# A change to a kernel

A Trainium2 kernel in raw Bass. Each change is traced through the code before it is run; then its result is given, and at the end why.

## The inputs

From the reference program:

~~~python
kernel_name = 'mk_cond_resid_d4_seqx_r8_8c8696'
~~~

The reference program's inputs, by name, type and shape:

~~~text
x: float32 [8, 256, 128]
cond_8: float32 [8, 8]
L0_cond_weight: float32 [8, 128, 128]
L0_cond_mask: float32 [128, 128]
L0_cond_bias: float32 [128]
L1_cond_W_base: float32 [128, 128]
L1_cond_b_base: float32 [128]
L1_cond_As: float32 [8, 16, 128]
L1_cond_Bs: float32 [8, 128, 16]
L2_cond_skill_gate: float32 [8, 128, 512]
L2_cond_skill_up: float32 [8, 128, 512]
L2_cond_skill_down: float32 [8, 512, 128]
L2_cond_shared_gate: float32 [128, 512]
L2_cond_shared_up: float32 [128, 512]
L2_cond_shared_down: float32 [512, 128]
L3_cond_W_up: float32 [8, 256, 128]
L3_cond_b_up: float32 [8, 256]
L3_cond_W_gate: float32 [8, 256, 128]
L3_cond_b_gate: float32 [8, 256]
L3_cond_W_down: float32 [8, 128, 256]
L3_cond_b_down: float32 [8, 128]
~~~

## The kernel

This version passes the check below. Lines that stand in the diff are not repeated here, as marked.

~~~python
from contextlib import ExitStack
import numpy as np
import concourse.bass as bass
from concourse import mybir
F32 = mybir.dt.float32
F32R = mybir.dt.float32r
I32 = mybir.dt.int32
ALU = mybir.AluOpType
ACT = mybir.ActivationFunctionType
AX_X = mybir.AxisListType.X
P = 128
B, S, D = 8, 256, 128
E = 8
RANK = 16
LORA_SCALE = 32.0 / RANK
I_MOE = 512
H_L3 = 256
TOKENS = B * S
PAIR = 2 * S
PAIRS = B // 2
SLAB = 3 * 256
SLAB_GU = 512
HALVES = I_MOE // 256
SLABS_EXPERTS = E * HALVES
SLABS_L3 = E
SHARED_AT = (SLABS_EXPERTS + SLABS_L3) * SLAB
SLABS = SLABS_EXPERTS + SLABS_L3 + HALVES
MOE_LAYER_SCALE = 1.0 / 12
TBLK = D // RANK
UNITS_SHARED = PAIRS * 4
UNITS_ROUTED = B * 4
PREPS = UNITS_ROUTED + B
R0 = UNITS_SHARED
T0 = UNITS_SHARED + UNITS_ROUTED
W_SLOTS = 4
DMA = 16
C_BLOCK = 0
C_DELTA = C_BLOCK + E
C_RANK = C_DELTA + RANK
C_IDENT = C_RANK + E
C_COLS = C_IDENT + P
def build(nc, xT, cond, consts, w_l0, lin, vecs, slabs, outT):
    with ExitStack() as ctx:
        def sb(name, shape, dt=F32):
            return ctx.enter_context(nc.sbuf_tensor(name, shape, dt))
        def bank(name):
            return ctx.enter_context(nc.psum_tensor(name, [P, 512], F32))
        def sem(name):
            return ctx.enter_context(nc.semaphore(name))
        w_all = sb("w_all", [P, SLABS * SLAB])
        x_in = sb("x_in", [P, TOKENS])
        cond_sb = sb("cond_sb", [P, B, E])
        const_sb = sb("const_sb", [P, C_COLS])
        w_l0_sb = sb("w_l0_sb", [P, TBLK, P])
        lin_sb = sb("lin_sb", [P, 4, P])
        vec_sb = sb("vec_sb", [P, 2 + 5 * E])
        block_of = const_sb[:, C_BLOCK:C_BLOCK + E]
        delta = const_sb[:, C_DELTA:C_DELTA + RANK]
        rank_e = const_sb[:, C_RANK:C_RANK + E]
        ident = const_sb[:, C_IDENT:C_IDENT + P]
        mask, lora_a, lora_bT, w_baseT = (lin_sb[:, k, :] for k in range(4))
        bias_l0, bias_l1 = vec_sb[:, 0:1], vec_sb[:, 1:2]
        bias_l3 = vec_sb[:, 2:].rearrange("p (k e) -> p k e", e=E)
        cond_blk = sb("cond_blk", [P, B, E])
        cond_row = sb("cond_row", [P, B])
        y_diag = sb("y_diag", [P, B, RANK])
        lora_bw = sb("lora_bw", [P, B, P])
        base_i = sb("base_i", [P, P])
        w0_b = sb("w0_b", [P, B, P])
        r1_b = sb("r1_b", [P, B, P])
        m_b = sb("m_b", [P, B, P])
        c_b = sb("c_b", [P, B])
        x_res = sb("x_res", [P, TOKENS])
        x_hi = sb("x_hi", [P, TOKENS], F32R)
        x_lo = sb("x_lo", [P, TOKENS], F32R)
        top1 = sb("top1", [P, B])
        shifted = sb("shifted", [P, B, E])
        expd = sb("expd", [P, B, E])
        exp_sum = sb("exp_sum", [P, B])
        probs = sb("probs", [P, B, E])
        hit = sb("hit", [P, 2, B, E])
        key = sb("key", [P, B, E])
        first = sb("first", [P, 2, B])
        one_hot = sb("one_hot", [P, 2, B, E])
        rest = sb("rest", [P, B, E])
        top2 = sb("top2", [P, B])
        picked = sb("picked", [P, 2, B, E])
        w_pick = sb("w_pick", [P, 2, B])
        w_sum = sb("w_sum", [P, B])
        w_norm = sb("w_norm", [P, 2, B])
        w_part = sb("w_part", [P, 2, B])
        w_route = sb("w_route", [P, 2 * B])
        slab_at = sb("slab_at", [1, PREPS], I32)
        bias_prod = sb("bias_prod", [P, 5, B, E])
        bias_b = sb("bias_b", [P, 5, B])
        sh_hi = sb("sh_hi", [P, HALVES * SLAB], F32R)
        sh_lo = sb("sh_lo", [P, HALVES * SLAB], F32R)
        w_hi = sb("w_hi", [P, W_SLOTS, SLAB], F32R)
        w_lo = sb("w_lo", [P, W_SLOTS, SLAB], F32R)
        h_act = sb("h_act", [P, 2, 512])
        h_full = sb("h_full", [P, 2, 512])
        h_hi = sb("h_hi", [P, 2, 512], F32R)
        h_lo = sb("h_lo", [P, 2, 512], F32R)
        gate_ps = [bank("gate0"), bank("gate1")]
# ... lines 105 to 112 stand in the diff
        w0_sum, lora_sum = sem("w0_sum"), sem("lora_sum")
        w0_ready, r1_ready = sem("w0_ready"), sem("r1_ready")
        m_sum, m_ready = sem("m_sum"), sem("m_ready")
        c_sum, c_ready = sem("c_sum"), sem("c_ready")
        x2_sum, x2_ready, x2_hi, x2_lo = sem("x2_sum"), sem("x2_ready"), sem("x2_hi"), sem("x2_lo")
        shift_ready, exp_ready, table_ready = sem("shift_ready"), sem("exp_ready"), sem("table_ready")
        sh_hi_ready, sh_lo_ready = sem("sh_hi_ready"), sem("sh_lo_ready")
        gate_ready, up_ready = sem("gate_ready"), sem("up_ready")
        act_done, prod_done = sem("act_done"), sem("prod_done")
        h_hi_done, h_lo_done = sem("h_hi_done"), sem("h_lo_done")
        down_done, acc_read = sem("down_done"), sem("acc_read")
        gu_hi_done, gu_lo_done = sem("gu_hi_done"), sem("gu_lo_done")
        wd_hi_done, wd_lo_done = sem("wd_hi_done"), sem("wd_lo_done")
        x3_hi, x3_lo = sem("x3_hi"), sem("x3_lo")
        block = ctx.enter_context(nc.Block())
        def rows(ap, b):
            return ap.unsqueeze(1).to_broadcast([P, b, ap.shape[-1]])
# ... lines 130 to 139 stand in the diff
                at = slice(e * HALVES * SLAB, (e + 1) * HALVES * SLAB)
                sp.dma_start(w_all[:, at], slabs[:, at]).then_inc(d_experts, DMA)
            for e in range(0, E, 2):
                at = slice((SLABS_EXPERTS + e) * SLAB, (SLABS_EXPERTS + e + 2) * SLAB)
                sp.dma_start(w_all[:, at], slabs[:, at]).then_inc(d_l3, DMA)
            for b in range(B):
                sp.wait_ge(acc_read, PAIRS + B + b + 1)
                sp.dma_start(outT[:, b * S:(b + 1) * S], x_in[:, b * S:(b + 1) * S]).then_inc(d_out, DMA)
            sp.wait_ge(d_out, B * DMA)
        @block.tensor
        def _(pe):
            def mm(out, lhsT, rhs, start, stop):
                return nc.tensor.matmul(out, lhsT, rhs, start=start, stop=stop)
            def split_product(out, a_hi, a_lo, b_hi, b_lo, start=True, stop=True):
                mm(out, a_hi, b_hi, start, False)
# ... lines 155 to 190 stand in the diff
                if not first_use:
                    pe.wait_ge(act_done, u - 1)
                    pe.wait_ge(prod_done, u - 1)
            def shared_up(p, c, first_use=False):
                u = 4 * p + c
                banks_free(u, first_use)
                at = (c // 2) * SLAB + (c % 2) * P
                tok = bass.ds(p * PAIR, PAIR)
                for out, off, done in ((gate_ps[c % 2], 0, gate_ready), (up_ps[c % 2], 256, up_ready)):
                    w = slice(at + off, at + off + P)
                    split_product(out[:], sh_hi[:, w], sh_lo[:, w], x_hi[:, tok], x_lo[:, tok]).then_inc(done, 1)
            def hidden_split(u):
                pe.wait_ge(h_hi_done, u + 1)
                pe.wait_ge(h_lo_done, u + 1)
            def shared_down(p, c, first_use=False):
                u = 4 * p + c
                hidden_split(u)
                if c == 0 and not first_use:
                    pe.wait_ge(acc_read, p)
                at = (c // 2) * SLAB + SLAB_GU + (c % 2) * P
                w = slice(at, at + P)
                split_product(acc_ps[0][:], sh_hi[:, w], sh_lo[:, w], h_hi[:, c % 2, :], h_lo[:, c % 2, :],
                              c == 0, c == 3).then_inc(down_done, 1)
            def slab_up(u, q, slot, b):
                banks_free(u, False)
                pe.wait_ge(gu_hi_done, q + 1)
                pe.wait_ge(gu_lo_done, q + 1)
                tok = bass.ds(b * S, S)
                for out, off, done in ((gate_ps[slot % 2], 0, gate_ready), (up_ps[slot % 2], 256, up_ready)):
                    for c in range(2):
                        w = slice(off + c * P, off + (c + 1) * P)
                        last = split_product(out[:, c * S:(c + 1) * S], w_hi[:, slot, w], w_lo[:, slot, w],
                                             x_hi[:, tok], x_lo[:, tok])
                    last.then_inc(done, 1)
            def slab_down(u, q, slot, acc, start, stop):
                hidden_split(u)
                pe.wait_ge(wd_hi_done, q + 1)
                pe.wait_ge(wd_lo_done, q + 1)
                for c in range(2):
                    w = slice(SLAB_GU + c * P, SLAB_GU + (c + 1) * P)
                    h = slice(c * S, (c + 1) * S)
                    last = split_product(acc[:, 0:S], w_hi[:, slot, w], w_lo[:, slot, w],
                                         h_hi[:, slot % 2, h], h_lo[:, slot % 2, h],
                                         start and c == 0, stop and c == 1)
                last.then_inc(down_done, 1)
            def routed_down(b, j):
# ... lines 237 to 251 stand in the diff
            for j in range(4):
                slab_up(R0 + j, j, j, 0)
                if j < 2:
                    shared_down(PAIRS - 1, j + 2)
                else:
                    routed_down(0, j - 2)
            with pe.Fori(1, B) as b:
                for j in range(4):
                    slab_up(R0 + 4 * b + j, 4 * b + j, j, b)
                    routed_down(b if j >= 2 else b - 1, (j + 2) % 4)
            def l3_down(t):
                pe.wait_ge(acc_read, PAIRS + B + t - 1 if t else PAIRS + B)
                slab_down(T0 + t, UNITS_ROUTED + t, t % 4, acc_ps[t % 2], True, True)
            for t in range(B):
                pe.wait_ge(x3_hi, t + 1)
                pe.wait_ge(x3_lo, t + 1)
                slab_up(T0 + t, UNITS_ROUTED + t, t % 4, t)
                if t < 2:
                    routed_down(B - 1, t + 2)
                else:
                    l3_down(t - 2)
            l3_down(B - 2)
# ... lines 274 to 279 stand in the diff
            for k in range(HALVES):
# ... lines 281 to 290 stand in the diff
                    act.wait_ge(prod_done, u - 1)
                nc.scalar.activation(h_act[:, k, :], gate_ps[k][:], ACT.Gelu_apprx_tanh).then_inc(act_done, 1)
            def round_h(u, k):
                act.wait_ge(prod_done, u + 1)
                if not (isinstance(u, int) and u < 2):
                    act.wait_ge(down_done, u - 1)
                nc.scalar.activation(h_hi[:, k, :], h_full[:, k, :], ACT.Copy).then_inc(h_hi_done, 1)
            def round_gate_up(q):
                slot = q % 4 if isinstance(q, int) else q[1]
                q = q if isinstance(q, int) else q[0]
                at = act.value_load(slab_at[0:1, bass.ds(q, 1)], min_val=0, max_val=SHARED_AT - SLAB)
                if not (isinstance(q, int) and q < 4):
                    act.wait_ge(up_ready, q + R0 - 3)
                nc.scalar.activation(w_hi[:, slot, 0:SLAB_GU], w_all[:, bass.ds(at, SLAB_GU)],
                                     ACT.Copy).then_inc(gu_hi_done, 1)
            def round_down(q):
                slot = q % 4 if isinstance(q, int) else q[1]
                q = q if isinstance(q, int) else q[0]
                at = act.value_load(slab_at[0:1, bass.ds(q, 1)], min_val=0, max_val=SHARED_AT - SLAB)
                if not (isinstance(q, int) and q < 4):
                    act.wait_ge(down_done, q + R0 - 3)
                nc.scalar.activation(w_hi[:, slot, SLAB_GU:], w_all[:, bass.ds(at + SLAB_GU, SLAB - SLAB_GU)],
                                     ACT.Copy).then_inc(wd_hi_done, 1)
            def round_x3(b):
                act.wait_ge(acc_read, PAIRS + b + 1)
                at = bass.ds(b * S, S)
# ... lines 317 to 322 stand in the diff
                for c in range(4):
                    round_h(4 * p + c - 1, (c - 1) % 2)
                    gelu(4 * p + c, c % 2)
            act.wait_ge(table_ready, 1)
            act.wait_ge(d_experts, E * DMA)
            for c in range(4):
                u = 4 * (PAIRS - 1) + c
                round_h(u - 1, (u - 1) % 2)
                gelu(u, u % 2)
                if c >= 1:
                    round_gate_up(c - 1)
                if c == 3:
                    round_down(0)
            def routed_batch(b, static):
                for j in range(4):
                    u = R0 + 4 * b + j
                    round_h(u - 1, (j - 1) % 2)
                    gelu(u, j % 2)
                    round_gate_up(4 * b + j + 3 if static else (4 * b + j + 3, (j + 3) % 4))
                    round_down(4 * b + j + 1 if static else (4 * b + j + 1, (j + 1) % 4))
                    if j == 2 and not static:
                        round_x3(b - 1)
            routed_batch(0, True)
            act.wait_ge(d_l3, E // 2 * DMA)
            with act.Fori(1, B) as b:
                routed_batch(b, False)
            for t in range(B):
                u = T0 + t
                round_h(u - 1, (u - 1) % 2)
                act.wait_ge(gate_ready, u + 1)
                act.wait_ge(prod_done, u - 1)
                for c in range(2):
                    last = nc.scalar.activation(h_act[:, t % 2, c * S:(c + 1) * S],
                                                gate_ps[t % 2][:, c * S:(c + 1) * S], ACT.Silu,
                                                bias=bias_b[:, c, t:t + 1])
                last.then_inc(act_done, 1)
                if UNITS_ROUTED + t + 3 < PREPS:
                    round_gate_up(UNITS_ROUTED + t + 3)
                if UNITS_ROUTED + t + 1 < PREPS:
                    round_down(UNITS_ROUTED + t + 1)
# ... lines 363 to 368 stand in the diff
            steps = [0]
            def then(ins):
                steps[0] += 1
                ins.then_inc(dve_step, 1)
# ... lines 373 to 378 stand in the diff
            V.tensor_tensor(y_diag[:], cond_row[:].unsqueeze(2).to_broadcast([P, B, RANK]),
# ... lines 380 to 389 stand in the diff
                kk = slice(4 * k, 4 * k + 4)
                V.tensor_tensor(
                    w0_b[:].rearrange("o b (k t) -> o k b t", t=RANK)[:, kk],
                    spare[k][:].rearrange("o (k b t) -> o k b t", k=4, t=RANK),
                    mask.rearrange("o (k t) -> o k t", t=RANK)[:, kk].unsqueeze(2).to_broadcast([P, 4, B, RANK]),
                    ALU.mult).then_inc(w0_ready, 1)
            for k in range(2):
# ... lines 397 to 465 stand in the diff
                    dve.wait_ge(down_done, u - 1)
                V.tensor_tensor(h_lo[:, k, :], h_full[:, k, :], h_hi[:, k, :].bitcast(F32),
                                ALU.subtract).then_inc(h_lo_done, 1)
            def product(u, k, weight=None):
                dve.wait_ge(act_done, u + 1)
                dve.wait_ge(up_ready, u + 1)
                if weight is None:
                    ins = V.tensor_tensor(h_full[:, k, :], h_act[:, k, :], up_ps[k][:], ALU.mult)
                else:
                    ins = V.scalar_tensor_tensor(h_full[:, k, :], h_act[:, k, :], weight, up_ps[k][:],
                                                 ALU.mult, ALU.mult)
                ins.then_inc(prod_done, 1)
            def add_acc(at, n, down):
                dve.wait_ge(down_done, down)
                V.tensor_tensor(x_res[:, bass.ds(at, n)], acc_ps[0][:, 0:n], x_res[:, bass.ds(at, n)],
                                ALU.add).then_inc(acc_read, 1)
            def lo_gate_up(q, slot):
                at = dve.value_load(slab_at[0:1, bass.ds(q, 1)], min_val=0, max_val=SHARED_AT - SLAB)
# ... lines 484 to 504 stand in the diff
                    lo_h(u - 1, (c - 1) % 2)
                    if c == 1:
                        add_acc((p - 1) * PAIR, PAIR, 4 * p)
# ... lines 508 to 515 stand in the diff
            dve.wait_ge(d_experts, E * DMA)
            shared_pair(PAIRS - 1, True)
            def routed_batch(b, start):
                for j in range(4):
                    u = R0 + 4 * b + j
                    lo_h(u - 1, (j - 1) % 2)
                    if j == 1:
                        if start:
                            add_acc((PAIRS - 1) * PAIR, PAIR, R0)
                        else:
# ... lines 526 to 534 stand in the diff
                routed_batch(b, False)
            def finish(t):
                dve.wait_ge(down_done, T0 + t + 1)
                at = slice(t * S, (t + 1) * S)
                V.scalar_tensor_tensor(x_in[:, at], acc_ps[t % 2][:, 0:S], bias_b[:, 4, t:t + 1], x_res[:, at],
                                       ALU.add, ALU.add).then_inc(acc_read, 1)
            for t in range(B):
                u = T0 + t
                lo_h(u - 1, (u - 1) % 2)
                if t == 1:
                    add_acc((B - 1) * S, S, T0)
                if t >= 2:
                    finish(t - 2)
                dve.wait_ge(act_done, u + 1)
                dve.wait_ge(up_ready, u + 1)
                for c in range(2):
                    at = slice(c * S, (c + 1) * S)
                    last = V.scalar_tensor_tensor(h_full[:, t % 2, at], up_ps[t % 2][:, at],
                                                  bias_b[:, 2 + c, t:t + 1], h_act[:, t % 2, at],
                                                  ALU.add, ALU.mult)
# ... lines 555 to 564 stand in the diff
def constants():
    p = np.arange(P)
    c = np.zeros((P, C_COLS), np.float32)
    c[:, C_BLOCK:C_BLOCK + E] = p[:, None] // RANK == np.arange(E)
    c[:, C_DELTA:C_DELTA + RANK] = p[:, None] % RANK == np.arange(RANK)
    c[:, C_RANK:C_RANK + E] = E - np.arange(E)
    c[:, C_IDENT:] = np.eye(P)
    return c
def kernel(x, cond_8, L0_cond_weight, L0_cond_mask, L0_cond_bias, L1_cond_W_base, L1_cond_b_base,
           L1_cond_As, L1_cond_Bs, L2_cond_skill_gate, L2_cond_skill_up, L2_cond_skill_down,
           L2_cond_shared_gate, L2_cond_shared_up, L2_cond_shared_down, L3_cond_W_up, L3_cond_b_up,
           L3_cond_W_gate, L3_cond_b_gate, L3_cond_W_down, L3_cond_b_down):
    import concourse.bacc as bacc
    from concourse.bass_utils import run_bass_kernel_spmd
    a = np.asarray
    cat = np.concatenate
    def moe_slabs(gate, up, down):
        n = gate.shape[0]
        cols = [w.reshape(n, D, HALVES, 256).transpose(1, 0, 2, 3) for w in (gate, up)]
        rows = down.reshape(n, HALVES, 2, P, D).transpose(3, 0, 1, 2, 4).reshape(P, n, HALVES, 2 * D)
        return cat([*cols, rows], axis=3).reshape(P, n * HALVES * SLAB)
    up3, gate3 = (a(w).transpose(2, 0, 1) for w in (L3_cond_W_up, L3_cond_W_gate))
    down3 = a(L3_cond_W_down).transpose(2, 0, 1).reshape(2, P, E, D).transpose(1, 2, 0, 3).reshape(P, E, 2 * D)
    slabs = cat([
        moe_slabs(a(L2_cond_skill_gate), a(L2_cond_skill_up), a(L2_cond_skill_down)),
        cat([up3, gate3, down3], axis=2).reshape(P, E * SLAB),
        moe_slabs(a(L2_cond_shared_gate)[None], a(L2_cond_shared_up)[None], a(L2_cond_shared_down)[None]),
    ], axis=1)
    w_l0 = a(L0_cond_weight).reshape(E, D, TBLK, RANK).transpose(0, 3, 2, 1).reshape(P, TBLK, D)
    lin = np.stack([a(L0_cond_mask), a(L1_cond_As).reshape(P, D),
                    a(L1_cond_Bs).transpose(0, 2, 1).reshape(P, D), a(L1_cond_W_base).T], axis=1)
    chunks = [a(v).reshape(E, 2, P).transpose(2, 1, 0).reshape(P, 2 * E) for v in (L3_cond_b_up, L3_cond_b_gate)]
    vecs = cat([a(L0_cond_bias)[:, None], a(L1_cond_b_base)[:, None], *chunks, a(L3_cond_b_down).T], axis=1)
    data = {
        "xT": a(x).transpose(2, 0, 1).reshape(P, TOKENS), "cond": a(cond_8), "consts": constants(),
        "w_l0": w_l0, "lin": lin, "vecs": vecs, "slabs": slabs,
    }
    data = {k: np.ascontiguousarray(v) for k, v in data.items()}
    nc = bacc.Bacc("TRN2", target_bir_lowering=False, num_devices=1)
    args = {k: nc.dram_tensor(k, v.shape, F32, kind="ExternalInput").ap() for k, v in data.items()}
    outT = nc.dram_tensor("outT", (P, TOKENS), F32, kind="ExternalOutput").ap()
    build(nc, outT=outT, **args)
    r = run_bass_kernel_spmd(nc, [data], core_ids=[0])
    got = r.results[0]["outT"]
    return np.ascontiguousarray(got.reshape(P, B, S).transpose(1, 2, 0))
~~~

## The check

Each version is built for the chip and then run in the instruction-level simulator with its race detector on. The run must end, and the outputs must be finite and agree with the reference within bounds. A version can fail by a data race, a semaphore race, a deadlock, NaN or inf, wrong values, a read of memory that it has not written, or a refusal by the build. The simulator fills memory that was never written with NaN and refuses most reads of bytes that still belong to an earlier tile.

## Change 1, to the kernel above

~~~diff
--- before.py
+++ after.py
@@ -105,8 +105,8 @@
         up_ps = [bank("up0"), bank("up1")]
         acc_ps = [bank("acc0"), bank("acc1")]
         spare = [bank("spare0"), bank("spare1")]
-        d_small, d_lin, d_x, d_shared, d_experts, d_l3 = (
-            sem(n) for n in ("d_small", "d_lin", "d_x", "d_shared", "d_experts", "d_l3"))
+        d_small, d_lin, d_w_l0, d_x, d_shared, d_experts, d_l3 = (
+            sem(n) for n in ("d_small", "d_lin", "d_w_l0", "d_x", "d_shared", "d_experts", "d_l3"))
         d_out = sem("d_out")
         dve_step = sem("dve_step")
         y_ready, bw_ready = sem("y_ready"), sem("bw_ready")
@@ -130,10 +130,8 @@
         @block.sync
         def _(sp):
             sp.dma_start(cond_sb[:, :, :], cond.unsqueeze(0).to_broadcast([P, B, E])).then_inc(d_small, DMA)
-            sp.dma_start(const_sb[:, :], consts).then_inc(d_small, DMA)
-            sp.dma_start(vec_sb[:, :], vecs).then_inc(d_small, DMA)
-            sp.dma_start(w_l0_sb[:, :, :], w_l0).then_inc(d_lin, DMA)
             sp.dma_start(lin_sb[:, :, :], lin).then_inc(d_lin, DMA)
+            sp.dma_start(w_l0_sb[:, :, :], w_l0).then_inc(d_w_l0, DMA)
             sp.dma_start(x_in[:, :], xT).then_inc(d_x, DMA)
             sp.dma_start(w_all[:, SHARED_AT:], slabs[:, SHARED_AT:]).then_inc(d_shared, DMA)
             for e in range(E):
@@ -155,36 +153,35 @@
                 mm(out, a_lo, b_hi, False, False)
                 return mm(out, a_hi, b_lo, False, stop)
             pe.wait_ge(y_ready, 1)
-            pe.wait_ge(d_lin, 2 * DMA)
+            pe.wait_ge(d_w_l0, DMA)
             for k in range(TBLK):
                 at = (k % 4) * P
                 last = mm(spare[k // 4][:, at:at + P], w_l0_sb[:, k, :],
                           y_diag[:].rearrange("p b t -> p (b t)"), True, True)
                 if k % 4 == 3:
                     last.then_inc(w0_sum, 1)
-            pe.wait_ge(bw_ready, 1)
             for k in range(2):
+                pe.wait_ge(bw_ready, k + 1)
                 mm(gate_ps[k][:], lora_a, lora_bw[:, 4 * k:4 * k + 4, :].rearrange("p b o -> p (b o)"),
                    True, True).then_inc(lora_sum, 1)
-            for k in range(2):
-                pe.wait_ge(w0_ready, 2)
-                pe.wait_ge(r1_ready, k + 1)
-                for b in range(4 * k, 4 * k + 4):
-                    at = (b % 4) * P
-                    last = mm(up_ps[k][:, at:at + P], w0_b[:, b, :], r1_b[:, b, :], True, True)
-                last.then_inc(m_sum, 1)
+            pe.wait_ge(r1_ready, 2)
             for b in range(B):
                 last = mm(acc_ps[1][:, b:b + 1], r1_b[:, b, :], bias_l0, True, True)
             last.then_inc(c_sum, 1)
-            x2_banks = [acc_ps[0], spare[0], spare[1], acc_ps[0]]
+            pe.wait_ge(w0_ready, 2)
+            for b in range(B):
+                at = (b % 4) * P
+                last = mm(up_ps[b // 4][:, at:at + P], w0_b[:, b, :], r1_b[:, b, :], True, True)
+                if b % 2 == 1:
+                    last.then_inc(m_sum, 1)
             pe.wait_ge(d_x, DMA)
-            for p in range(PAIRS):
-                pe.wait_ge(m_ready, p // 2 + 1)
-                if p == 3:
-                    pe.wait_ge(x2_ready, 1)
+            def x2(p):
+                pe.wait_ge(m_ready, p + 1)
+                if p >= 2:
+                    pe.wait_ge(x2_ready, p - 1)
                 for k in range(2):
                     b = 2 * p + k
-                    last = mm(x2_banks[p][:, k * S:(k + 1) * S], m_b[:, b, :],
+                    last = mm(spare[p % 2][:, k * S:(k + 1) * S], m_b[:, b, :],
                               x_in[:, b * S:(b + 1) * S], True, True)
                 last.then_inc(x2_sum, 1)
             def banks_free(u, first_use):
@@ -237,15 +234,22 @@
                 if j == 0:
                     pe.wait_ge(acc_read, PAIRS + b)
                 slab_down(R0 + 4 * b + j, 4 * b + j, j, acc_ps[0], j == 0, j == 3)
-            pe.wait_ge(sh_hi_ready, HALVES)
-            pe.wait_ge(sh_lo_ready, HALVES)
-            pe.wait_ge(x2_hi, PAIRS)
-            pe.wait_ge(x2_lo, PAIRS)
+            x2(0)
+            x2(1)
+            pe.wait_ge(m_ready, PAIRS)
+            pe.wait_ge(x2_hi, 1)
+            pe.wait_ge(x2_lo, 1)
             for c in range(4):
+                pe.wait_ge(sh_hi_ready, c // 2 + 1)
+                pe.wait_ge(sh_lo_ready, c // 2 + 1)
                 shared_up(0, c, first_use=c < 2)
+                if c < 2:
+                    x2(c + 2)
                 if c >= 2:
                     shared_down(0, c - 2, first_use=True)
             with pe.Fori(1, PAIRS) as p:
+                pe.wait_ge(x2_hi, p + 1)
+                pe.wait_ge(x2_lo, p + 1)
                 for c in range(4):
                     shared_up(p, c)
                     shared_down(p if c >= 2 else p - 1, (c + 2) % 4)
@@ -274,6 +278,8 @@
             l3_down(B - 1)
         @block.scalar
         def _(act):
+            act.dma_start(const_sb[:, :], consts).then_inc(d_small, DMA)
+            act.dma_start(vec_sb[:, :], vecs).then_inc(d_small, DMA)
             act.wait_ge(shift_ready, 1)
             nc.scalar.activation(expd[:], shifted[:], ACT.Exp).then_inc(exp_ready, 1)
             act.wait_ge(d_shared, DMA)
@@ -281,10 +287,18 @@
                 at = slice(k * SLAB, (k + 1) * SLAB)
                 nc.scalar.activation(sh_hi[:, at], w_all[:, SHARED_AT + k * SLAB:SHARED_AT + (k + 1) * SLAB],
                                      ACT.Copy).then_inc(sh_hi_ready, 1)
-            for p in range(PAIRS):
+            act.wait_ge(c_ready, 1)
+            def x2(p):
+                act.wait_ge(x2_sum, p + 1)
+                for b in (2 * p, 2 * p + 1):
+                    last = nc.scalar.activation(x_res[:, b * S:(b + 1) * S],
+                                                spare[p % 2][:, (b % 2) * S:(b % 2 + 1) * S],
+                                                ACT.Identity, bias=c_b[:, b:b + 1])
+                last.then_inc(x2_ready, 1)
                 act.wait_ge(x2_ready, p + 1)
                 at = slice(p * PAIR, (p + 1) * PAIR)
                 nc.scalar.activation(x_hi[:, at], x_res[:, at], ACT.Copy).then_inc(x2_hi, 1)
+            x2(0)
             def gelu(u, k):
                 act.wait_ge(gate_ready, u + 1)
                 if not (isinstance(u, int) and u < 2):
@@ -317,6 +331,7 @@
                 nc.scalar.activation(x_hi[:, at], x_res[:, at], ACT.Copy).then_inc(x3_hi, 1)
             gelu(0, 0)
             for c in range(1, 4):
+                x2(c)
                 round_h(c - 1, (c - 1) % 2)
                 gelu(c, c % 2)
             with act.Fori(1, PAIRS - 1) as p:
@@ -363,6 +378,37 @@
                 if t == 2:
                     round_x3(B - 1)
             round_h(T0 + B - 1, (B - 1) % 2)
+        @block.gpsimd
+        def _(pool):
+            for p in range(1, PAIRS):
+                pool.wait_ge(x2_hi, p + 1)
+                at = slice(p * PAIR, (p + 1) * PAIR)
+                nc.gpsimd.tensor_tensor(x_lo[:, at], x_res[:, at], x_hi[:, at].bitcast(F32),
+                                        ALU.subtract).then_inc(x2_lo, 1)
+            def lo_down(q, slot):
+                at = pool.value_load(slab_at[0:1, bass.ds(q, 1)], min_val=0, max_val=SHARED_AT - SLAB)
+                pool.wait_ge(wd_hi_done, q + 1)
+                nc.gpsimd.tensor_tensor(w_lo[:, slot, SLAB_GU:], w_all[:, bass.ds(at + SLAB_GU, SLAB - SLAB_GU)],
+                                        w_hi[:, slot, SLAB_GU:].bitcast(F32), ALU.subtract).then_inc(wd_lo_done, 1)
+            def lo_x3(b):
+                pool.wait_ge(x3_hi, b + 1)
+                at = bass.ds(b * S, S)
+                nc.gpsimd.tensor_tensor(x_lo[:, at], x_res[:, at], x_hi[:, at].bitcast(F32),
+                                        ALU.subtract).then_inc(x3_lo, 1)
+            pool.wait_ge(table_ready, 1)
+            pool.wait_ge(d_experts, E * DMA)
+            for q in range(5):
+                lo_down(q, q % 4)
+            pool.wait_ge(d_l3, E // 2 * DMA)
+            with pool.Fori(1, B) as b:
+                for j in range(4):
+                    lo_down(4 * b + j + 1, (j + 1) % 4)
+                    if j == 2:
+                        lo_x3(b - 1)
+            for q in range(UNITS_ROUTED + 1, PREPS):
+                lo_down(q, q % 4)
+                if q == UNITS_ROUTED + 3:
+                    lo_x3(B - 1)
         @block.vector
         def _(dve):
             V = nc.vector
@@ -373,6 +419,44 @@
                 dve.wait_ge(dve_step, steps[0])
             def over_e(ap):
                 return ap.unsqueeze(2).to_broadcast([P, B, E])
+            def choose():
+                then(V.tensor_tensor(hit[:, 0], cond_sb[:], over_e(top1[:]), ALU.is_equal))
+                then(V.tensor_tensor(key[:], hit[:, 0], rows(rank_e, B), ALU.mult))
+                then(V.tensor_reduce(first[:, 0], key[:], AX_X, ALU.max))
+                then(V.tensor_tensor(one_hot[:, 0], rows(rank_e, B), over_e(first[:, 0]), ALU.is_equal))
+                then(V.scalar_tensor_tensor(rest[:], one_hot[:, 0], -3.0e38, cond_sb[:], ALU.mult, ALU.add))
+                then(V.tensor_reduce(top2[:], rest[:], AX_X, ALU.max))
+                then(V.tensor_tensor(hit[:, 1], rest[:], over_e(top2[:]), ALU.is_equal))
+                then(V.tensor_tensor(key[:], hit[:, 1], rows(rank_e, B), ALU.mult))
+                then(V.tensor_reduce(first[:, 1], key[:], AX_X, ALU.max))
+                then(V.tensor_tensor(one_hot[:, 1], rows(rank_e, B), over_e(first[:, 1]), ALU.is_equal))
+            def weigh():
+                dve.wait_ge(exp_ready, 1)
+                then(V.tensor_reduce(exp_sum[:], expd[:], AX_X, ALU.add))
+                then(V.reciprocal(exp_sum[:], exp_sum[:]))
+                then(V.tensor_tensor(probs[:], expd[:], over_e(exp_sum[:]), ALU.mult))
+                for k in range(2):
+                    then(V.tensor_tensor(picked[:, k], probs[:], one_hot[:, k], ALU.mult))
+                then(V.tensor_reduce(w_pick[:], picked[:], AX_X, ALU.add))
+                then(V.tensor_tensor(w_sum[:], w_pick[:, 0], w_pick[:, 1], ALU.add))
+                then(V.reciprocal(w_sum[:], w_sum[:]))
+                then(V.tensor_tensor(w_norm[:], w_pick[:], rows(w_sum[:], 2), ALU.mult))
+                then(V.tensor_scalar(w_part[:], w_norm[:], 1.0 - MOE_LAYER_SCALE, None, ALU.mult))
+                then(V.scalar_tensor_tensor(w_route[:].rearrange("p (b k) -> p k b", k=2), w_norm[:],
+                                            MOE_LAYER_SCALE, w_part[:], ALU.mult, ALU.add))
+            def tabulate():
+                table = slab_at[0:1, 0:UNITS_ROUTED].rearrange("p (b k h) -> p k b h", k=2, h=HALVES)
+                for k in range(2):
+                    for h in range(HALVES):
+                        V.tensor_scalar(table[:, k, :, h], first[0:1, k], -float(HALVES * SLAB),
+                                        float((E * HALVES + h) * SLAB), ALU.mult, ALU.add)
+                V.tensor_scalar(slab_at[0:1, UNITS_ROUTED:], first[0:1, 0], -float(SLAB),
+                                float((SLABS_EXPERTS + E) * SLAB), ALU.mult, ALU.add).then_inc(table_ready, 1)
+            def choose_biases():
+                for k in range(5):
+                    last = V.tensor_tensor(bias_prod[:, k], rows(bias_l3[:, k], B), one_hot[:, 0], ALU.mult)
+                then(last)
+                then(V.tensor_reduce(bias_b[:], bias_prod[:], AX_X, ALU.add))
             dve.wait_ge(d_small, 3 * DMA)
             then(V.tensor_tensor(cond_blk[:], cond_sb[:], rows(block_of, B), ALU.mult))
             then(V.tensor_reduce(cond_row[:], cond_blk[:], AX_X, ALU.add))
@@ -380,10 +464,13 @@
                             rows(delta, B), ALU.mult).then_inc(y_ready, 1)
             then(V.tensor_reduce(top1[:], cond_sb[:], AX_X, ALU.max))
             V.tensor_tensor(shifted[:], cond_sb[:], over_e(top1[:]), ALU.subtract).then_inc(shift_ready, 1)
-            dve.wait_ge(d_lin, 2 * DMA)
-            V.scalar_tensor_tensor(lora_bw[:], rows(lora_bT, B), LORA_SCALE,
-                                   cond_row[:].unsqueeze(2).to_broadcast([P, B, P]),
-                                   ALU.mult, ALU.mult).then_inc(bw_ready, 1)
+            choose()
+            dve.wait_ge(d_lin, DMA)
+            for k in range(2):
+                bb = slice(4 * k, 4 * k + 4)
+                V.scalar_tensor_tensor(lora_bw[:, bb], rows(lora_bT, 4), LORA_SCALE,
+                                       cond_row[:, bb].unsqueeze(2).to_broadcast([P, 4, P]),
+                                       ALU.mult, ALU.mult).then_inc(bw_ready, 1)
             then(V.tensor_tensor(base_i[:], ident, w_baseT, ALU.add))
             for k in range(2):
                 dve.wait_ge(w0_sum, k + 1)
@@ -397,69 +484,27 @@
                 dve.wait_ge(lora_sum, k + 1)
                 V.tensor_tensor(r1_b[:, 4 * k:4 * k + 4, :], gate_ps[k][:].rearrange("c (b o) -> c b o", b=4),
                                 rows(base_i[:], 4), ALU.add).then_inc(r1_ready, 1)
-            for k in range(2):
+            dve.wait_ge(c_sum, 1)
+            V.tensor_scalar(c_b[:], acc_ps[1][:, 0:B], bias_l1, None, ALU.add).then_inc(c_ready, 1)
+            dve.wait_ge(r1_ready, 2)
+            for k in range(PAIRS):
                 dve.wait_ge(m_sum, k + 1)
-                dve.wait_ge(r1_ready, k + 1)
-                V.tensor_tensor(m_b[:, 4 * k:4 * k + 4, :], up_ps[k][:].rearrange("c (b o) -> c b o", b=4),
-                                r1_b[:, 4 * k:4 * k + 4, :], ALU.add).then_inc(m_ready, 1)
-            dve.wait_ge(c_sum, 1)
-            then(V.tensor_scalar(c_b[:], acc_ps[1][:, 0:B], bias_l1, None, ALU.add))
-            x2_banks = [acc_ps[0], spare[0], spare[1], acc_ps[0]]
-            def lo_x2(p):
-                dve.wait_ge(x2_hi, p + 1)
-                at = slice(p * PAIR, (p + 1) * PAIR)
-                V.tensor_tensor(x_lo[:, at], x_res[:, at], x_hi[:, at].bitcast(F32),
-                                ALU.subtract).then_inc(x2_lo, 1)
-            for p in range(PAIRS):
-                dve.wait_ge(x2_sum, p + 1)
-                V.tensor_tensor(x_res[:, p * PAIR:(p + 1) * PAIR].rearrange("o (b s) -> o b s", b=2),
-                                x2_banks[p][:].rearrange("o (b s) -> o b s", b=2),
-                                c_b[:, 2 * p:2 * p + 2].unsqueeze(2).to_broadcast([P, 2, S]),
-                                ALU.add).then_inc(x2_ready, 1)
-                if p:
-                    lo_x2(p - 1)
-            lo_x2(PAIRS - 1)
-            for k in range(HALVES):
+                bb = slice(2 * k, 2 * k + 2)
+                V.tensor_tensor(m_b[:, bb, :],
+                                up_ps[k // 2][:, (k % 2) * 2 * P:(k % 2 + 1) * 2 * P].rearrange(
+                                    "c (b o) -> c b o", b=2),
+                                r1_b[:, bb, :], ALU.add).then_inc(m_ready, 1)
+            def lo_shared(k):
                 at = slice(k * SLAB, (k + 1) * SLAB)
                 dve.wait_ge(sh_hi_ready, k + 1)
-                dve.wait_ge(d_shared, DMA)
                 V.tensor_tensor(sh_lo[:, at], w_all[:, SHARED_AT + k * SLAB:SHARED_AT + (k + 1) * SLAB],
                                 sh_hi[:, at].bitcast(F32), ALU.subtract).then_inc(sh_lo_ready, 1)
-            def routing():
-                then(V.tensor_tensor(hit[:, 0], cond_sb[:], over_e(top1[:]), ALU.is_equal))
-                then(V.tensor_tensor(key[:], hit[:, 0], rows(rank_e, B), ALU.mult))
-                then(V.tensor_reduce(first[:, 0], key[:], AX_X, ALU.max))
-                then(V.tensor_tensor(one_hot[:, 0], rows(rank_e, B), over_e(first[:, 0]), ALU.is_equal))
-                then(V.scalar_tensor_tensor(rest[:], one_hot[:, 0], -3.0e38, cond_sb[:], ALU.mult, ALU.add))
-                then(V.tensor_reduce(top2[:], rest[:], AX_X, ALU.max))
-                then(V.tensor_tensor(hit[:, 1], rest[:], over_e(top2[:]), ALU.is_equal))
-                then(V.tensor_tensor(key[:], hit[:, 1], rows(rank_e, B), ALU.mult))
-                then(V.tensor_reduce(first[:, 1], key[:], AX_X, ALU.max))
-                then(V.tensor_tensor(one_hot[:, 1], rows(rank_e, B), over_e(first[:, 1]), ALU.is_equal))
-                dve.wait_ge(exp_ready, 1)
-                then(V.tensor_reduce(exp_sum[:], expd[:], AX_X, ALU.add))
-                then(V.reciprocal(exp_sum[:], exp_sum[:]))
-                then(V.tensor_tensor(probs[:], expd[:], over_e(exp_sum[:]), ALU.mult))
-                for k in range(2):
-                    then(V.tensor_tensor(picked[:, k], probs[:], one_hot[:, k], ALU.mult))
-                then(V.tensor_reduce(w_pick[:], picked[:], AX_X, ALU.add))
-                then(V.tensor_tensor(w_sum[:], w_pick[:, 0], w_pick[:, 1], ALU.add))
-                then(V.reciprocal(w_sum[:], w_sum[:]))
-                then(V.tensor_tensor(w_norm[:], w_pick[:], rows(w_sum[:], 2), ALU.mult))
-                then(V.tensor_scalar(w_part[:], w_norm[:], 1.0 - MOE_LAYER_SCALE, None, ALU.mult))
-                then(V.scalar_tensor_tensor(w_route[:].rearrange("p (b k) -> p k b", k=2), w_norm[:],
-                                            MOE_LAYER_SCALE, w_part[:], ALU.mult, ALU.add))
-                table = slab_at[0:1, 0:UNITS_ROUTED].rearrange("p (b k h) -> p k b h", k=2, h=HALVES)
-                for k in range(2):
-                    for h in range(HALVES):
-                        V.tensor_scalar(table[:, k, :, h], first[0:1, k], -float(HALVES * SLAB),
-                                        float((E * HALVES + h) * SLAB), ALU.mult, ALU.add)
-                V.tensor_scalar(slab_at[0:1, UNITS_ROUTED:], first[0:1, 0], -float(SLAB),
-                                float((SLABS_EXPERTS + E) * SLAB), ALU.mult, ALU.add).then_inc(table_ready, 1)
-                for k in range(5):
-                    last = V.tensor_tensor(bias_prod[:, k], rows(bias_l3[:, k], B), one_hot[:, 0], ALU.mult)
-                then(last)
-                then(V.tensor_reduce(bias_b[:], bias_prod[:], AX_X, ALU.add))
+            dve.wait_ge(d_shared, DMA)
+            lo_shared(0)
+            dve.wait_ge(x2_hi, 1)
+            V.tensor_tensor(x_lo[:, 0:PAIR], x_res[:, 0:PAIR], x_hi[:, 0:PAIR].bitcast(F32),
+                            ALU.subtract).then_inc(x2_lo, 1)
+            lo_shared(1)
             def lo_h(u, k):
                 dve.wait_ge(h_hi_done, u + 1)
                 if not (isinstance(u, int) and u < 2):
@@ -484,21 +529,16 @@
                 dve.wait_ge(gu_hi_done, q + 1)
                 V.tensor_tensor(w_lo[:, slot, 0:SLAB_GU], w_all[:, bass.ds(at, SLAB_GU)],
                                 w_hi[:, slot, 0:SLAB_GU].bitcast(F32), ALU.subtract).then_inc(gu_lo_done, 1)
-            def lo_down(q, slot):
-                at = dve.value_load(slab_at[0:1, bass.ds(q, 1)], min_val=0, max_val=SHARED_AT - SLAB)
-                dve.wait_ge(wd_hi_done, q + 1)
-                V.tensor_tensor(w_lo[:, slot, SLAB_GU:], w_all[:, bass.ds(at + SLAB_GU, SLAB - SLAB_GU)],
-                                w_hi[:, slot, SLAB_GU:].bitcast(F32), ALU.subtract).then_inc(wd_lo_done, 1)
-            def lo_x3(b):
-                dve.wait_ge(x3_hi, b + 1)
-                at = bass.ds(b * S, S)
-                V.tensor_tensor(x_lo[:, at], x_res[:, at], x_hi[:, at].bitcast(F32),
-                                ALU.subtract).then_inc(x3_lo, 1)
             product(0, 0)
             for c in range(1, 4):
                 lo_h(c - 1, (c - 1) % 2)
                 product(c, c % 2)
-            routing()
+                if c == 1:
+                    tabulate()
+                if c == 2:
+                    weigh()
+                if c == 3:
+                    choose_biases()
             def shared_pair(p, last):
                 for c in range(4):
                     u = 4 * p + c
@@ -508,8 +548,6 @@
                     product(u, c % 2)
                     if last and c >= 1:
                         lo_gate_up(c - 1, c - 1)
-                    if last and c == 3:
-                        lo_down(0, 0)
             with dve.Fori(1, PAIRS - 1) as p:
                 shared_pair(p, False)
             dve.wait_ge(table_ready, 1)
@@ -526,9 +564,6 @@
                             add_acc((b - 1) * S, S, R0 + 4 * b)
                     product(u, j % 2, w_route[:, bass.ds(2 * b + j // 2, 1)])
                     lo_gate_up(4 * b + j + 3, (j + 3) % 4)
-                    lo_down(4 * b + j + 1, (j + 1) % 4)
-                    if j == 3 and not start:
-                        lo_x3(b - 1)
             routed_batch(0, True)
             dve.wait_ge(d_l3, E // 2 * DMA)
             with dve.Fori(1, B) as b:
@@ -555,10 +590,6 @@
                 last.then_inc(prod_done, 1)
                 if UNITS_ROUTED + t + 3 < PREPS:
                     lo_gate_up(UNITS_ROUTED + t + 3, (t + 3) % 4)
-                if UNITS_ROUTED + t + 1 < PREPS:
-                    lo_down(UNITS_ROUTED + t + 1, (t + 1) % 4)
-                if t == 3:
-                    lo_x3(B - 1)
             lo_h(T0 + B - 1, (B - 1) % 2)
             finish(B - 2)
             finish(B - 1)
~~~

### Trace

1. The hunks, in order.
 - Semaphore `d_w_l0` is added.
 - The sync queue drops the `consts` and `vecs` loads, and `w_l0` moves to `d_w_l0`.
 - PE: `bw_ready` is waited per half. The c matmuls (`acc_ps[1]`) move ahead of the M matmuls (`up_ps`). `m_sum` is incremented every second b. `x2(p)` uses `spare[p % 2]`.
 - PE: `x2` is interleaved with the first shared pair, and the `x2_hi`/`x2_lo` and `sh_hi_ready`/`sh_lo_ready` waits are split.
 - ACT: two loads are issued here. `x2` now writes `x_res` and `x_hi`.
 - A gpsimd block takes `x_lo` for pairs 1..3, `lo_down` and `lo_x3`.
 - DVE: routing is cut into `choose`, `tabulate`, `weigh` and `choose_biases`. `lora_bw` is made in halves, `m_b` in four quarters. `c_b` increments `c_ready`. `lo_down` and `lo_x3` leave.

2. Loads. `d_small` gets 16 from sync and 32 from ACT, and its only wait is `3 * DMA` = 48, the full total, so mixed arrivals cannot meet it early. DVE waits `d_lin` 16 before reading `lora_bT`, `w_baseT` and `mask`. PE waits `d_w_l0` 16 before `w_l0_sb`. PE's `lora_a` is covered through `bw_ready`, and `bias_l0` through `y_ready`, which follows `d_small`. Every moved read has its producer.

3. `lora_bw` halves. Matmul k reads b in 4k..4k+3 after `bw_ready` k+1. DVE writes the halves in that order. Closed.

4. The c matmuls. PE waits `r1_ready` 2, writes `acc_ps[1][:, b:b + 1]` for b 0..7, and increments `c_sum` once. DVE reads the bank after `c_sum` 1, and PE next writes that bank in `l3_down(1)`. Nothing writes it during the read.

5. The M matmuls: may a reader touch a bank that PE is still writing? The lines are `last = mm(up_ps[b // 4][:, at:at + P], ...)` with `if b % 2 == 1: last.then_inc(m_sum, 1)`.
 - b=0 writes `up_ps[0]` columns 0..127, b=1 columns 128..255, and `m_sum` becomes 1.
 - b=2 and b=3 follow with no wait, writing `up_ps[0]` columns 256..511, and `m_sum` becomes 2.
 - b=4,5 fill half of `up_ps[1]` (`m_sum` 3), and b=6,7 the rest (`m_sum` 4).
 - DVE runs `dve.wait_ge(m_sum, k + 1)`. At k=0 it needs only 1 and reads `up_ps[0][:, 0:256]`.

 Each `bank(...)` is [P, 512] F32, 2048 bytes per partition, one whole bank. All 128 partitions are used, so all four quadrants coincide.

6. Does another wait order that read after b=3? Before the loop DVE waits `c_sum` 1 and `r1_ready` 2, and both precede the M matmuls. PE has no wait between b=1 and b=2; its `w0_ready` 2 wait precedes b=0. So DVE's read at `m_sum` 1 is unordered with PE's writes for b=2 and b=3 in the same bank. The same holds at k=2 with `up_ps[1]`, where b=6 and b=7 follow. Columns are disjoint, but the Trainium skill's PSUM page states that a TensorE write and a VectorE read of one bank and quadrant at once raise PSUM_COLLISION even for disjoint columns. At k=0 the reader is released exactly as PE starts the next fp32 matmul into the bank, unless DVE is late with `c_b`. The old code incremented only after all four b of a bank. This place stays open as a fault.

7. PE `x2`. `spare[0]` and `spare[1]` were drained at `w0_ready` 2. p=2 rewrites `spare[0]` after `x2_ready` 1, p=3 rewrites `spare[1]` after `x2_ready` 2, and ACT increments `x2_ready` after its second read. Each bank is written in full before `x2_sum`. ACT waits `c_ready` for `c_b`. No collision here.

8. `x2_lo` has two incrementing engines: can Pool meet PE's wait for 1? Pool's first needs `x2_hi` 2, from ACT `x2(1)`, which follows `gelu(0, 0)`. That needs `gate_ready` 1, from `shared_up(0, 0)`, after PE passed `x2_lo` 1. So the first increment is DVE's. Pool then gives 2, 3, 4 in order.

9. Deadlock in the prologue. ACT `x2(0)` needs `x2_sum` 1, which needs `m_ready` 1 and `d_x`. DVE's `x2_hi` wait comes after all `m_ready`. PE `x2(2)` needs `x2_ready` 1, already given. `x2(3)` needs 2, from ACT `x2(1)` after `gelu(0)`, whose gate is already computed. ACT `x2(2)` and `x2(3)` need sums 3 and 4, issued before `shared_up(0, 2)`. No cycle.

10. Pool counts. `lo_down` static q = 0..4, then b=1: 5..8, b=7: 29..32, then 33..39; `PREPS` = 40. ACT does `round_x3(b-1)` after `round_down(4b+3)`, as Pool does at j=2; the last comes after q=35 on both. Rewriting a `w_lo` slot follows `wd_hi_done`, behind ACT's `down_done` wait for unit q-4, so PE's read has ended. Operands are all SBUF, legal for gpsimd, and each Pool core reads its own partitions.

11. `x_res`: `add_acc` on a pair follows its down products, which follow PE's `x2_lo` wait, so Pool's read is over. `first`, `one_hot` and `top1` precede `tabulate`, `weigh` and `choose_biases` through `then`. `table_ready` is incremented by the last table write, and Pool waits on it before `value_load`.

12. Weighing: loads, semaphores, Pool hand-offs and spare banks close. The quarter-wise `m_sum` leaves a DVE read and PE writes in one PSUM bank without order, on the first pass through `up_ps[0]` and again in `up_ps[1]`. It comes early and nothing else fails before it. A bank conflict reported as a data race is forecast; the doubt is only whether the detector works by bank or by byte.

Verdict before the run: it fails with a data race (chance of passing: 14 in 100).

### Result

The version failed with a data race.

~~~text
PsumBankConflict: PSUM bank conflict (core 0): DVE READ(up0) and the earlier PE WRITE(up0) both use PSUM bank 2, partitions 0-31, and nothing orders them: the earlier instruction is PE instruction #22 and engine DVE is only synchronized with PE instructions through #20.
Prior Instruction I-115 :  PE Matmult out=[dt.float32@up0_set+384:[[512, 128], [1, 128]]] in=[dt.float32@r1_b_set+384:[[1024, 128], [1, 128]], dt.float32@w0_b_set+384:[[1024, 128], [1, 128]]] start_tensor_calc=True stop_tensor_calc=True tile_size=(128, 128) tile_position=(0, 0)  update:S[m_sum]++1
Current Instruction I-1958 : DVE TensorTensor wait:S[m_sum]>=1 out=[dt.float32@m_b_set:[[1024, 128], [1, 256]]] in=[dt.float32@up0_set:[[512, 128], [1, 256]], dt.float32@r1_b_set:[[1024, 128], [1, 256]]] op=AluOpType.add  update:S[m_ready]++1
~~~

## Trying a fix

Steps 5 and 6 found this fault. DVE I-1958, released at `m_sum` 1, reads `up0` columns 0 to 255; PE #22, I-115 at +384, is b=3, while DVE is ordered only through #20, b=1. Each reader must wait for its bank's last matmul, at k=2 too.

~~~diff
--- before.py
+++ after.py
@@ -489,5 +489,5 @@
             dve.wait_ge(r1_ready, 2)
             for k in range(PAIRS):
-                dve.wait_ge(m_sum, k + 1)
+                dve.wait_ge(m_sum, 2 * (k // 2) + 2)
                 bb = slice(2 * k, 2 * k + 2)
                 V.tensor_tensor(m_b[:, bb, :],
~~~

The thresholds become 2, 2, 4, 4, so both reads of `up_ps[0]` follow b=3 and both of `up_ps[1]` follow b=7. PE needs no `m_ready` between its M matmuls, so no wait cycle arises, and the four `m_ready` increments stay. Later increments of `m_sum` come from PE in order. The remaining risk is a second fault behind this one, in the Pool hand-offs or interleaved `x2`; their waits appear to close. Chance of passing: 87 in 100.

The patched version passed the check.

The pass confirms that waiting for 2, 2, 4, 4 on `m_sum` closes the reported fault; no chip ran it. The patch cures it, because each read now follows the last M product into its bank. It gives up the overlap of the first quarter's add with b=2 and b=3, and of the third's with b=6 and b=7; `m_ready` still comes in quarters. Putting each pair of products in a bank of its own could keep that overlap.

## Why change 1 failed

Two engines on one PSUM bank and quadrant need an order, whatever the columns; the rule comes from the Trainium skill's PSUM page. Before the change, `m_sum` rose once per bank, after its fourth product, so DVE's wait covered the whole bank. A chip is exposed too: an overlapping read and matmul write raise `PSUM_COLLISION` and mostly corrupt the read. Whether they overlap depends on timing (not run).

The trace in hindsight. Steps 5 and 6 decided it. The doubt in step 12, whether the detector works "by bank or by byte", is settled: by bank, since the read and the reported write use disjoint columns. PE's count recounts as 8 `w0` products, 2 LoRA products and 8 bias products, 18 in all, so b=0 is the 19th. Pool's `lo_down` runs 0..4, 5..32 and 33..39, and the last `round_x3` on ACT and the last `lo_x3` on Pool both follow q=35. Steps 7 to 11, on `x2`, the prologue and Pool, agree with the pass, since the patched version leaves those lines alone.

To carry over. When a change signals a PSUM consumer after part of a bank instead of the whole, check whether the producer still writes that same bank and quadrant without a wait, even in other columns. The consumer can wait for the producer's last write of that batch into the bank, the producer can wait for the consumer's read before it writes the bank and quadrant again, or each signalled part can get its own bank, which also requires checking that bank's previous reader and next writer.
